# A change to a kernel

A Trainium2 kernel in raw Bass. Each change is traced through the code before it is run; then its result is given, and at the end why.

## The inputs

From the reference program:

~~~python
kernel_name = 'mk_gps_d2_gnn_r16_e6b60b'
~~~

The reference program's inputs, by name, type and shape:

~~~text
x: float32 [6250, 256]
src: int32 [100000]
dst: int32 [100000]
edge_attr_10: float32 [100000, 10]
edge_attr_4: float32 [100000, 4]
L0_gnn_W1: float32 [256, 1024]
L0_gnn_b1: float32 [1024]
L0_gnn_gamma: float32 [1024]
L0_gnn_beta: float32 [1024]
L0_gnn_W2: float32 [1024, 256]
L0_gnn_b2: float32 [256]
L0_mix_w_norm1: float32 [256]
L0_mix_w_qkv: float32 [256, 768]
L0_mix_w_out: float32 [256, 256]
L0_mix_b_out: float32 [256]
L0_mix_w_norm2: float32 [256]
L0_ffn_router_w1: float32 [256, 128]
L0_ffn_router_b1: float32 [128]
L0_ffn_router_w2: float32 [128, 6]
L0_ffn_router_b2: float32 [6]
L0_ffn_expert_w1: float32 [6, 256, 256]
L0_ffn_expert_b1: float32 [6, 256]
L0_ffn_expert_w2: float32 [6, 256, 256]
L0_ffn_expert_b2: float32 [6, 256]
L0_ffn_expert_w3: float32 [6, 256, 256]
L0_ffn_expert_b3: float32 [6, 256]
L1_gnn_w_00_0: float32 [64, 64]
L1_gnn_w_11_0: float32 [64, 64]
L1_gnn_w_01_1: float32 [64, 64]
L1_gnn_w_10_1: float32 [64, 64]
L1_gnn_fc_w1: float32 [10, 64]
L1_gnn_fc_w2: float32 [64, 1]
L1_mix_Wqkv: float32 [1536, 256]
L1_mix_Wout: float32 [256, 512]
L1_mix_bout: float32 [256]
L1_ffn_Wr: float32 [256, 8]
L1_ffn_br: float32 [8]
L1_ffn_W1: float32 [8, 256, 512]
L1_ffn_b1: float32 [8, 512]
L1_ffn_W2: float32 [8, 512, 256]
L1_ffn_b2: float32 [8, 256]
L1_ffn_gamma: float32 [256]
L1_ffn_beta: float32 [256]
~~~

## The kernel

This version passes the check below. Parts that the changes do not touch are left out, as marked.

~~~python
from contextlib import ExitStack
import concourse.bass as bass
from concourse import mybir
F32 = mybir.dt.float32
I32 = mybir.dt.int32
U32 = mybir.dt.uint32
ALU = mybir.AluOpType
ACT = mybir.ActivationFunctionType
AX = mybir.AxisListType.X
ds = bass.ds
N, D, E = 6250, 256, 100000
P = 128
TN = 125
# ... lines 14 to 18 left out
GE = 2 * TN
NG = E // GE
RR = 100
RU = E // RR
ST = RU // TN
# ... lines 24 to 27 left out
H1, HD1 = 8, 64
# ... lines 29 to 34 left out
    def done(self, ins, name):
        assert self.names[self.at % len(self.names)] == name, (self.names, self.at, name)
        self.at += 1
        ins.then_inc(self.sem, 1)
    def wait(self, eng, i, name):
        value = i * len(self.names) + self.names.index(name) + 1
        if not isinstance(value, int) or value > 0:
            eng.wait_ge(self.sem, value)
# ... lines 43 to 47 left out
    def wait(self, eng, u, h):
        value = 16 * self.per * (h + 1)
        if not isinstance(value, int) or value > 0:
            eng.wait_ge(self.sems[u], value)
def pipeline(eng, n, stages, unroll=2):
    deepest = max(lag for _, lag in stages)
    steps = n + deepest
    first = deepest + unroll
    def one(s, k=None):
        for fn, lag in stages:
            i = s - lag
            if k is not None:
                fn(k * unroll + i, i % unroll, k + i // unroll)
            elif 0 <= i < n:
                fn(i, i % unroll, i // unroll)
# ... lines 63 to 73 left out
def gps_kernel(nc, A, out):
# ... lines 75 to 90 left out
        def sb(self, name, shape, dt=F32):
            return self.ctx.enter_context(nc.sbuf_tensor(f"{self.name}_{name}", shape, dt))
# ... lines 93 to 95 left out
        def steps(self, name, *names):
            return Steps(self.sem(name), *names)
        def landing(self, name, slots, per=1):
            return Landing([self.sem(f"{name}{u}") for u in range(slots)], per)
    def sb(name, shape, dt=F32):
        return top.enter_context(nc.sbuf_tensor(name, shape, dt))
# ... lines 102 to 107 left out
    with top:
# ... lines 109 to 112 left out
        neg_half = sb("neg_half", [P, 16])
# ... lines 114 to 128 left out
        idx_d = scratch("idx_d", (P, RR * ST), I32)
# ... lines 130 to 132 left out
        base_d = scratch("base_d", (1, NG), I32)
        flag_d = scratch("flag_d", (1, 1), I32)
# ... lines 135 to 137 left out
        s_held = {engine: sem(f"held_{engine}") for engine in ("DVE", "PE", "Pool")}
        with nc.Block() as block:
            @block.gpsimd
            def _(e):
# ... lines 142 to 145 left out
                e.memset(neg_half[:, :], -0.5).then_inc(s_const, 1)
# ... lines 147 to 155 left out
        with Phase("p0") as ph:
            raw_i = ph.sb("raw_i", [RR, 2, RU], I32)
            raw_f = ph.sb("raw_f", [RR, 2, RU])
            idx = ph.sb("idx", [TN, RR, ST], I32)
            dst = ph.sb("dst", [TN, NG, 2])
            base = ph.sb("base", [TN, NG])
            base_i = ph.sb("base_i", [1, NG], I32)
            rel = ph.sb("rel", [TN, NG, 2])
            ok = ph.sb("ok", [TN, NG, 2])
            left = ph.sb("left", [TN, NG, 2])
            bad = ph.sb("bad", [TN, 1])
            flag = ph.sb("flag", [1, 1], I32)
            s_in, s_f, s_t, s_c, s_b, s_x, s_g, s_out = (ph.sem(n) for n in
                                                         ("in", "f", "t", "c", "b", "x", "g", "out"))
            with nc.Block() as block:
                @block.sync
                def _(e):
                    for k, name in enumerate(("src", "dst")):
                        e.dma_start(raw_i[:, k, :], A[name].rearrange("(r u) -> r u", u=RU)).then_inc(s_in, 16)
                    e.wait_ge(s_x, 1)
                    e.dma_start(idx_d[0:TN, :], idx[:, :, :].rearrange("p r s -> p (r s)")).then_inc(s_out, 16)
                    e.dma_start(rel_d[0:TN, :], rel[:, :, :].rearrange("p g j -> p (g j)")).then_inc(s_out, 16)
                    e.dma_start(left_d[0:TN, :], left[:, :, :].rearrange("p g j -> p (g j)")).then_inc(s_out, 16)
                    e.dma_start(base_d[:, :], base_i[:, :]).then_inc(s_out, 16)
                    e.dma_start(flag_d[:, :], flag[:, :]).then_inc(s_out, 16)
                    e.wait_ge(s_out, 5 * 16)
                @block.tensor
                def _(e):
                    e.wait_ge(s_f, 2)
                    for k in range(2):
                        for s in range(ST):
                            at = (s % 4) * RR
                            mm = e.transpose(ps[0:TN, 2 * k + s // 4, at:at + RR],
                                             raw_f[:, k, s * TN:(s + 1) * TN], ident[0:RR, 0:RR])
                    mm.then_inc(s_t, 1)
                    e.wait_ge(s_c, 4)
                    e.matmul(ps[0:TN, 4, 0:NG], ones[0:1, 0:TN], dst[0:1, :, 0],
                             start=True, stop=True).then_inc(s_b, 1)
                    e.wait_ge(s_g, 1)
                    e.matmul(ps[0:1, 5, 0:1], bad[:, :], ones[0:TN, 0:1], start=True, stop=True).then_inc(s_b, 1)
                @block.vector
                def _(e):
                    e.wait_ge(s_in, 32)
                    for k in range(2):
                        e.tensor_copy(raw_f[:, k, :], raw_i[:, k, :]).then_inc(s_f, 1)
                    e.wait_ge(s_t, 1)
                    for k, to in enumerate((idx[:, :, :], dst[:, :, :].rearrange("p (r q) j -> p r (q j)", r=RR))):
                        for b in range(2):
                            e.tensor_copy(to[:, :, 4 * b:4 * b + 4],
                                          ps[0:TN, 2 * k + b, 0:4 * RR].rearrange("p (s r) -> p r s", s=4))\
                             .then_inc(s_c, 1)
                    box = [0]
                    s_v = ph.sem("v")
                    def step(ins):
                        chained(e, ins, s_v, box)
                    e.wait_ge(s_b, 1)
                    step(e.tensor_scalar(base[:, :], ps[0:TN, 4, 0:NG], 0.0, float(N), ALU.max, ALU.min))
                    step(e.tensor_copy(base_i[:, :], base[0:1, :]))
                    e.wait_ge(s_c, 4)
                    wide = base[:, :].unsqueeze(2).broadcast_to([TN, NG, 2])
                    step(e.tensor_tensor(rel[:, :, :], dst[:, :, :], wide, ALU.subtract))
                    step(e.tensor_scalar(left[:, :, :], rel[:, :, :], 0.0, None, ALU.is_ge))
                    step(e.scalar_tensor_tensor(ok[:, :, :], rel[:, :, :], float(WIN), left[:, :, :],
                                                ALU.is_lt, ALU.mult))
                    step(e.scalar_tensor_tensor(rel[:, :, :], rel[:, :, :], 1.0, ok[:, :, :], ALU.add, ALU.mult))
                    step(e.tensor_scalar(rel[:, :, :], rel[:, :, :], -1.0, None, ALU.add))
                    step(e.tensor_scalar(ok[:, :, :], ok[:, :, :], -1.0, 1.0, ALU.mult, ALU.add))
                    e.tensor_reduce(bad[:, :], ok[:, :, :].rearrange("p g j -> p (g j)"), AX, ALU.add).then_inc(s_g, 1)
                    step(e.scalar_tensor_tensor(left[:, :, :], dst[:, :, :], 1.0, ok[:, :, :], ALU.add, ALU.mult))
                    step(e.tensor_scalar(left[:, :, :], left[:, :, :], -1.0, None, ALU.add))
                    e.wait_ge(s_b, 2)
                    step(e.tensor_copy(flag[:, :], ps[0:1, 5, 0:1]))
                    e.sem_inc(s_x, 1)
        class Rider:
            def __init__(self, period, end=None, **stages):
                self.period, self.end, self.stages = period, end, stages
            def on(self, e, engine, turn):
                def every(fn):
                    def stage(i, u, h):
                        if u % self.period == 0:
                            fn(e, h * (turn // self.period) + u // self.period, u // self.period, h)
                    return stage
                return [(every(fn), lag) for fn, lag in self.stages.get(engine, ())]
        def sum_edges(name, rows_d, weighted, add, riders=()):
            UG = 4
            TURN = 4 * UG if riders else 2 * UG
            def groups(e, engine, stages):
# ... lines 243 to 250 stand in the diff
            parts = 4 if weighted else 1
            with Phase(name) as ph:
                idx = ph.sb("idx", [TN, RR, ST], I32)
# ... lines 254 to 260 stand in the diff
                    wt = ph.sb("wt", [TN, NG, 2, 4])
                    hotw = ph.sb("hotw", [TN, HS, 2, 4, WIN])
                start = ph.sb("start", [TN, 1])
# ... lines 264 to 270 stand in the diff
                def make_hot(e, pair, u):
                    return e.tensor_tensor(hot[:, u, :, :],
                                           iota[0:TN, 0:width].unsqueeze(1).broadcast_to([TN, 2, width]),
                                           pair.unsqueeze(2).broadcast_to([TN, 2, width]), ALU.is_equal)
                def make_weighted(e, w_pair, u):
                    return [e.tensor_tensor(hotw[:, u, j, :, :],
                                            hot[:, u, j, :].unsqueeze(1).broadcast_to([TN, 4, WIN]),
                                            w_pair[:, j, :].unsqueeze(2).broadcast_to([TN, 4, WIN]), ALU.mult)
                            for j in range(2)]
                def sums(e, b, u, slot):
                    for c in range(DC):
                        for j in range(2):
                            lhs = got[:, slot + j, c * P:(c + 1) * P]
                            if weighted:
                                at, n = (0, 4 * WIN) if c == 0 else (4 * WIN, 3 * WIN)
                                rhs = hotw[:, u, j, :, :].rearrange("p k w -> p (k w)")[:, c * WIN:4 * WIN]
                            else:
                                at, n, rhs = c * P, P, hot[:, u, j, :]
                            mm = e.matmul(ps[:, b, at:at + n], lhs, rhs, start=(j == 0), stop=(j == 1))
                    return mm
                with nc.Block() as block:
                    @block.sync
                    def _(e):
                        loads = [(idx[:, :, :].rearrange("p r s -> p (r s)"), idx_d[0:TN, :]),
                                 (rel[:, :, :].rearrange("p g j -> p (g j)"), rel_d[0:TN, :]),
                                 (base[:, :], base_d), (flag[:, :], flag_d)]
                        if weighted:
                            loads.append((wt[:, :, :, :].rearrange("p g j k -> p (g j k)"), w_d[0:TN, :]))
                        for dst, src in loads:
                            e.dma_start(dst, src).then_inc(s_in, 16)
                        e.wait_ge(s_in, 16 * len(loads))
                        groups(e, "sync", [])
                        for rider in riders:
                            if rider.end:
                                rider.end(e)
                        if not weighted:
                            e.dma_start(w1[:, :, :], chunked(A["L0_gnn_W1"])).then_inc(s_w1, 16)
                    @block.scalar
                    def _(e):
                        groups(e, "scalar", [])
                    @block.gpsimd
                    def _(e):
# ... lines 313 to 329 stand in the diff
                        e.wait_ge(s_in, 16 * (4 + weighted))
                        def prepare(i, u, h):
                            summed.wait(e, i - HS, "sums")
                            ready.done(make_hot(e, rel[:, ds(i, 1), :].rearrange("p g j -> p (g j)"), u % HS), "hot")
                            if weighted:
                                ready.wait(e, i, "hot")
                                both = make_weighted(e, wt[:, ds(i, 1), :, :].rearrange("p g j k -> p (g j) k"), u % HS)
                                ready.done(both[1], "hotw")
                        def accumulate(i, u, h):
                            at = e.value_load(base[0:1, ds(i, 1)], min_val=0, max_val=N)
                            summed.wait(e, i, "sums")
                            added.wait(e, i - 1, "add")
                            added.done(add(e, at, u % BANKS), "add")
                        groups(e, "vector", [(prepare, 0), (accumulate, HS - 1)])
                    @block.tensor
                    def _(e):
                        def group(i, u, h):
                            slot = 2 * (u % UG)
                            landed.wait(e, slot, h)
                            landed.wait(e, slot + 1, h)
                            ready.wait(e, i, "hotw" if weighted else "hot")
                            added.wait(e, i - BANKS, "add")
                            summed.done(sums(e, u % BANKS, u % HS, slot), "sums")
                        groups(e, "tensor", [(group, 0)])
                NW = (N + WIN - 1) // WIN
                s_l, s_rows, s_hot, s_sum, s_add = (ph.sem(n) for n in ("l", "rows", "hot", "sum", "add"))
                s_idx, s_pe, s_dve, s_chain = (ph.sem(n) for n in ("idx", "go_pe", "go_dve", "chain"))
                with nc.Block() as block:
                    @block.sync
                    def _(e):
                        e.dma_start(rel[:, :, :].rearrange("p g j -> p (g j)"), left_d[0:TN, :]).then_inc(s_l, 16)
                        e.wait_ge(s_l, 16)
                    @block.gpsimd
                    def _(e):
                        some = e.value_load(flag[0:1, 0:1], min_val=0, max_val=E)
# ... lines 365 to 375 stand in the diff
                                    e.sem_clear(s)
                                e.sem_inc(s_pe, 1)
                                e.sem_inc(s_dve, 1)
                    @block.tensor
                    def _(e):
                        some = e.value_load(flag[0:1, 0:1], min_val=0, max_val=E)
                        with e.If(some > 0):
                            with e.Fori(0, NG) as g:
                                e.wait_ge(s_rows, g * 32 + 32)
                                e.sem_inc(s_held["PE"], 1)
                                with e.Fori(0, NW) as w:
                                    e.wait_ge(s_add, w + 1)
                                    e.wait_ge(s_hot, w + 1)
                                    sums(e, 0, 0, 0).then_inc(s_sum, 1)
                                e.wait_ge(s_pe, 1)
                                e.sem_clear(s_pe)
                    @block.vector
                    def _(e):
                        e.wait_ge(s_l, 16)
                        some = e.value_load(flag[0:1, 0:1], min_val=0, max_val=E)
                        links = 3 if weighted else 2
                        with e.If(some > 0):
                            with e.Fori(0, NG) as g:
                                e.memset(start[:, :], -float(WIN)).then_inc(s_chain, 1)
                                with e.Fori(0, NW) as w:
                                    e.wait_ge(s_chain, w * links + 1)
                                    e.tensor_scalar(start[:, :], start[:, :], float(WIN), None, ALU.add)\
                                     .then_inc(s_chain, 1)
                                    e.wait_ge(s_chain, w * links + 2)
                                    e.tensor_scalar(off[:, :], rel[:, ds(g, 1), :].rearrange("p g j -> p (g j)"),
                                                    start[:, 0:1], None, ALU.subtract).then_inc(s_chain, 1)
                                    e.wait_ge(s_chain, w * links + 3)
                                    ins = make_hot(e, off[:, :], 0)
                                    if weighted:
                                        ins.then_inc(s_chain, 1)
                                        e.wait_ge(s_chain, w * links + 4)
                                        ins = make_weighted(
                                            e, wt[:, ds(g, 1), :, :].rearrange("p g j k -> p (g j) k"), 0)[1]
                                    ins.then_inc(s_hot, 1)
                                    e.wait_ge(s_sum, w + 1)
                                    add(e, w * WIN, 0).then_inc(s_add, 1)
                                e.wait_ge(s_dve, 1)
                                e.sem_clear(s_dve)
        with Phase("p1") as ph:
            qT = ph.sb("qT", [P, DC, N])
            kv_acc = ph.sb("kv_acc", [P, DC * P + DC * HD0])
            inner = Phase("p1a")
            xin = inner.sb("xin", [TN, 2, 2, D])
            st = inner.sb("st", [TN, 2, 2, 6])
            mv = inner.sb("mv", [TN, 2, 2, 2])
            pre = inner.sb("pre", [TN, 2, 2, 2])
            rs = inner.sb("rs", [TN, 2, 2, 2])
            xn = inner.sb("xn", [TN, 2, 2, D])
            xr = inner.sb("xr", [TN, 2, 2, D])
            xrT = inner.sb("xrT", [P, 2, DC, BN])
            wqkv = inner.sb("wqkv", [P, DC, 3 * D])
            wn1 = inner.sb("wn1", [P, DC])
            ek = inner.sb("ek", [TN, 2, D])
            rk = inner.sb("rk", [TN, 2, D])
            k1 = inner.sb("k1", [TN, 2, 2, D])
            v1 = inner.sb("v1", [TN, 2, 2, D])
            eq = inner.sb("eq", [P, DC, BN])
            rq = inner.sb("rq", [P, DC, BN])
            s_w = inner.sem("w")
            s_ws = inner.sem("ws")
            x_in = inner.landing("x", 2)
            xn_out = inner.landing("xn", 2)
            stats = inner.steps("stats", "stats0", "stats1", "aggr0", "aggr1", "pre0", "pre1")
            root = inner.steps("root", "root")
            norm = inner.steps("norm", "xn0", "xn1", "xr0", "xr1")
            turn = inner.steps("turn", "xnT", "xrT")
            copied = inner.steps("copied", "cols", "xrT")
            proj = inner.steps("proj", "k", "q")
            acts = inner.steps("acts", "ek", "rk", "v", "eq", "rq")
            feat = inner.steps("feat", "k", "q")
            kvs = inner.steps("kvs", "kv")
            accd = inner.steps("accd", "acc")
            s_z = inner.sem("z")
            with nc.Block() as block:
                @block.sync
# ... lines 456 to 469 left out
                def _(e):
                    def roots(i, u, h):
                        stats.wait(e, i, "pre1")
                        norm.wait(e, i - 2, "xr1")
                        root.done(e.tensor_tensor(rs[:, u, :, :], pre[:, u, :, :],
                                                  neg_half[0:TN, 0:4].rearrange("p (a b) -> p a b", a=2),
                                                  ALU.pow), "root")
                    pipeline(e, NB, [(roots, 0)])
                @block.vector
                def _(e):
# ... lines 480 to 484 left out
                    def stage_stats(i, u, h):
# ... lines 486 to 493 left out
                        root.wait(e, i - 2, "root")
# ... lines 495 to 498 left out
                    def stage_norm(i, u, h):
                        root.wait(e, i, "root")
                        turn.wait(e, i - 2, "xrT")
                        xn_out.wait(e, u, h - 1)
                        for k, dst in enumerate((xn, xr)):
                            for t in range(2):
                                norm.done(e.tensor_scalar(dst[:, u, t, :], xin[:, u, t, :],
                                                          mv[:, u, t, 0:1], rs[:, u, t, k:k + 1],
# ... lines 507 to 662 left out
            def attention():
# ... lines 664 to 666 left out
                zs = inner.steps("zs", "eps", "inv", "qz")
# ... lines 668 to 671 left out
                roots2 = inner.steps("roots", "root")
# ... lines 673 to 691 left out
                def divide(e, i, u, h):
# ... lines 693 to 697 left out
                    zs.done(e.reciprocal(den[:, u, :, :], den[:, u, :, :]), "inv")
                    zs.wait(e, i, "inv")
# ... lines 700 to 712 left out
                def square(e, i, u, h):
# ... lines 714 to 720 left out
                def root(e, i, u, h):
                    msq.wait(e, i, "ms")
                    roots2.done(e.tensor_tensor(rr[:, u:u + 1], ss[:, u:u + 1], neg_half[0:TN, 0:1], ALU.pow), "root")
                def finish(e, i, u, h):
# ... lines 725 to 728 left out
                    roots2.wait(e, i, "root")
                    fin.done(e.scalar_tensor_tensor(hh[:, u, :], hw[:, u, :], rr[:, u:u + 1], hh[:, u, :],
                                                    ALU.mult, ALU.add), "y")
                return dict(sync=[(load, 4), (store, 17)], tensor=[(denominators, 2), (product, 6)],
                            vector=[(divide, 5), (add_xn, 8), (mean_square, 10), (finish, 16)],
                            scalar=[(square, 8)], gpsimd=[(root, 15)]), stored
            def radial_network():
# ... lines 736 to 753 left out
                def hidden(e, i, u, h):
                    copied.wait(e, i, "embT")
                    act.wait(e, i - 1, "silu")
                    for k in range(2):
                        half = slice(k * UU // 2, (k + 1) * UU // 2)
                        mm = e.matmul(ps[0:RR, 4 + k, 0:UU * C1 // 2], embT[:, u % 2, :],
                                      w1b[:, half, :].rearrange("p u c -> p (u c)"), start=True, stop=True)
# ... lines 761 to 774 left out
            def rider(period, parts):
                stages, end = parts
                return Rider(period, end, **stages)
# ... lines 778 to 781 left out
            sum_edges("p3", xn_d, False, add_columns,
                      riders=[rider(NG // NU, radial_network()), rider(NG // (2 * NB), attention())])
# ... lines 784 to 819 left out
        with Phase("p4") as ph:
# ... lines 821 to 830 left out
            with nc.Block() as block:
# ... lines 832 to 893 left out
                def _(e):
                    e.wait_ge(s_p, 1)
                    e.tensor_tensor(tmp[:, 1, :], tmp[:, 0, :], neg_half[:, 0:HC], ALU.pow).then_inc(s_p, 1)
# ... lines 897 to 908 left out
        class RowNorm:
            def __init__(self, ph, name, writes, tiles=2):
# ... lines 911 to 914 left out
                self.rs = ph.sb(f"{name}_rs", [TN, 2, tiles])
                self.stats = ph.steps(f"{name}_stats", *(f"stats{t}" for t in range(tiles)), *(f"aggr{t}" for t in range(tiles)),
                                      "pre")
                self.root = ph.steps(f"{name}_root", "root")
# ... lines 919 to 931 left out
            def roots(self, e, i, u):
                self.stats.wait(e, i, "pre")
                self.root.done(e.tensor_tensor(self.rs[:, u, :], self.pre[:, u, :], neg_half[0:TN, 0:self.tiles],
                                               ALU.pow), "root")
            def scaled(self, e, u, t, dst, src):
                return e.tensor_scalar(dst, src, self.mv[:, u, t, 0:1], self.rs[:, u, t:t + 1],
# ... lines 938 to 955 left out
        with Phase("p5") as ph:
# ... lines 957 to 979 left out
            with nc.Block() as block:
# ... lines 981 to 1058 left out
                def _(e):
                    pipeline(e, NB, [(lambda i, u, h: ln.roots(e, i, u), 0)])
                @block.vector
                def _(e):
# ... lines 1063 to 1076 left out
                    def f1_of(i, u, h):
                        ln.root.wait(e, i, "root")
# ... lines 1079 to 1088 left out
        with Phase("p5r") as ph:
# ... lines 1090 to 1101 left out
            with nc.Block() as block:
                @block.vector
                def _(e):
# ... lines 1105 to 1115 left out
                    step(e.reciprocal(big[:, :], big[:, :]))
# ... lines 1117 to 1123 left out
                    step(e.reciprocal(gate[:, :, 0], big[:, :]))
# ... lines 1125 to 1134 left out
        with Phase("p6") as ph:
# ... lines 1136 to 1157 left out
            with nc.Block() as block:
# ... lines 1159 to 1175 left out
                def at_block(when, fn):
                    def stage(m, u, h):
                        if u % NE == when:
                            fn(h * 2 + u // NE, u // NE, h)
                    return stage
                def experts(e, stages):
                    pipeline(e, NB * NE, stages, unroll=2 * NE)
# ... lines 1183 to 1260 left out
                def _(e):
                    pipeline(e, NB, [(lambda i, u, h: ln.roots(e, i, u), 0)])
                @block.vector
                def _(e):
                    def current(i, u, h):
                        mixed.wait(e, i * NE - NE - 1, "t1")
                        wturn.wait(e, i - 2, "t")
                        cur.done(e.tensor_copy(wcur[:, u, :, :], routes[:, ds(i * 2, 2), :]), "w")
                    def begin(i, u, h):
                        bias3.wait(e, i, "b3")
                        x_in.wait(e, u, h)
                        x_out.wait(e, u, h - 1)
                        init.done(e.tensor_tensor(acc[:, u, :, :], ps[0:TN, 7, :].rearrange("p (t f) -> p t f", t=2),
                                                  x1[:, u, :, :], ALU.add), "x1")
                    def weigh(m, u, h):
                        b = u // NE
                        if u % NE == 0:
                            init.wait(e, h * 2 + b, "x1")
                        else:
                            mixed.wait(e, m - 1, "t1")
                        up[2].wait(e, m, "mm")
                        for t in range(2):
                            mixed.done(e.scalar_tensor_tensor(acc[:, b, t, :], ps[0:TN, 4 + u % 2, t * D:(t + 1) * D],
                                                              wcur[:, b, t, u % NE:u % NE + 1], acc[:, b, t, :],
                                                              ALU.mult, ALU.add), f"t{t}")
                    def row_stats(i, u, h):
                        mixed.wait(e, i * NE + NE - 1, "t1")
                        ln.row_stats(e, i, u, acc[:, u, :, :])
                    def normed(i, u, h):
                        ln.root.wait(e, i, "root")
                        turn.wait(e, i - 2, "turn")
                        m_out.wait(e, u, h - 1)
                        for t in range(2):
                            ln.norm.done(ln.scaled(e, u, t, xm[:, u, t, 0:MUL], acc[:, u, t, 0:MUL]), f"s{t}")
                            ln.norm.done(ln.scaled(e, u, t, xm[:, u, t, MUL:D].rearrange("p (m i) -> p i m", m=3),
                                                   acc[:, u, t, MUL:D].rearrange("p (i m) -> p i m", m=3)), f"v{t}")
                    experts(e, [(at_block(NE - 1, normed), 5), (weigh, LC), (at_block(NE - 1, row_stats), LC),
                                (at_block(0, begin), 2), (at_block(0, current), 0)])
        p6w.__exit__(None)
        layer0.close()
        SL = 6
        layer1 = ExitStack()
        msg = layer1.enter_context(nc.sbuf_tensor("msg", [P, SL, NPAD], F32))
        INNER = H1 * HD1
        IC = INNER // P
        acc = layer1.enter_context(nc.sbuf_tensor("acc", [P, IC, P], F32))
        p7 = Phase("p7")
        wkv = p7.sb("wkv", [P, DC, 2 * INNER])
        means = p7.sb("means", [P, DC * 2 * H1])
        xmT = p7.sb("xmT", [P, DC, TN])
        sq = p7.sb("sq", [TN, 2 * H1, HD1])
        v1 = p7.sb("v1", [TN, INNER])
        k1 = p7.sb("k1", [TN, INNER])
        ms = p7.sb("ms", [TN, 2, 2 * H1])
        pr = p7.sb("pr", [TN, 2, H1])
        rs = p7.sb("rs", [TN, 2, H1])
        s_w, s_p, s_mz = (p7.sem(n) for n in ("w", "p", "msg_zero"))
        with nc.Block() as block:
            @block.sync
            def _(e):
                e.dma_start(wkv[:, :, :], chunked(A["L1_mix_WkvT"])).then_inc(s_w, 16)
                e.wait_ge(s_w, 16)
            @block.vector
            def _(e):
                e.memset(msg[:, 0:1, :], 0.0).then_inc(s_mz, 1)
                e.memset(acc[:, :, :], 0.0).then_inc(s_p, 1)
                e.wait_ge(s_w, 16)
                heads = wkv[:, :, :].rearrange("p c (h d) -> p (c h) d", d=HD1)
                e.tensor_reduce(means[:, :], heads, AX, ALU.add).then_inc(s_p, 1)
                e.wait_ge(s_p, 2)
                e.scalar_tensor_tensor(heads, means[:, :].unsqueeze(2).broadcast_to([P, DC * 2 * H1, HD1]),
                                       -1.0 / HD1, heads, ALU.mult, ALU.add).then_inc(s_p, 1)
            @block.gpsimd
            def _(e):
                e.memset(msg[:, 1:3, :], 0.0).then_inc(s_mz, 1)
                e.wait_ge(s_mz, 2 + SL - 3)
                e.wait_ge(s_p, 3)
            @block.scalar
            def _(e):
                for k in range(3, SL):
                    e.activation(msg[:, k, :], iota[:, 0:1].broadcast_to([P, NPAD]), ACT.Copy).then_inc(s_mz, 1)
        def kv_products():
            K, V, DOTS = (4, 7), 5, 6
            x_in = p7.landing("x", 1)
            proj = p7.steps("proj", "k", "v")
# ... lines 1346 to 1351 stand in the diff
            def load(e, i, u, h):
                proj.wait(e, i - 1, "v")
                x_in.start(e.dma_start(xmT[:, :, :],
                                       xmT_d[ds(h, 1), :, :].rearrange("b p (c t n) -> (b p) c t n", c=DC, t=2)
                                       [:, :, u, :]), 0)
            def project(e, i, u, h):
                x_in.wait(e, 0, i)
                for bank, name, at in ((K[u], "k", 0), (V, "v", INNER)):
                    if name == "k":
                        kn.wait(e, i - 2, "k")
                    else:
                        squares.wait(e, i - 1, "copy")
                    for c in range(DC):
                        mm = e.matmul(ps[0:TN, bank, :], xmT[:, c, :], wkv[:, c, at:at + INNER],
                                      start=(c == 0), stop=(c == DC - 1))
                    proj.done(mm, name)
            def square(e, i, u, h):
                sizes.wait(e, i - 1, "sum")
                dots.wait(e, i - 1, "dots")
                for q, bank, name in ((0, K[u], "k"), (H1, V, "v")):
                    proj.wait(e, i, name)
                    squares.done(e.activation(sq[:, q:q + H1, :].rearrange("p h d -> p (h d)"), ps[0:TN, bank, :],
                                              ACT.Square), name)
                squares.done(e.activation(v1[:, :], ps[0:TN, V, :], ACT.Copy), "copy")
            def size(e, i, u, h):
                squares.wait(e, i, "v")
                root.wait(e, i - 2, "root")
                sizes.done(e.tensor_reduce(ms[:, u, :], sq[:, :, :], AX, ALU.add), "sum")
                sizes.wait(e, i, "sum")
                sizes.done(e.tensor_scalar(ms[:, u, :], ms[:, u, :], 1.0 / HD1, 1e-5, ALU.mult, ALU.add), "mean")
                sizes.wait(e, i, "mean")
                sizes.done(e.tensor_tensor(pr[:, u, :], ms[:, u, 0:H1], ms[:, u, H1:2 * H1], ALU.mult), "prod")
# ... lines 1384 to 1392 stand in the diff
                                        ps[0:TN, K[u], :].rearrange("p (h d) -> p h d", h=H1),
                                        rs[:, u, :].unsqueeze(2).broadcast_to([TN, H1, HD1]), ALU.mult), "k")
            def products(e, i, u, h):
                kn.wait(e, i, "k")
                squares.wait(e, i, "copy")
                accd.wait(e, i - 1, "acc")
                for j in range(IC):
                    js = slice(j * P, (j + 1) * P)
                    mm = e.matmul(ps[:, DOTS, js], v1[:, js], k1[:, js], start=True, stop=True)
                dots.done(mm, "dots")
            def accumulate(e, i, u, h):
                dots.wait(e, i, "dots")
                accd.wait(e, i - 1, "acc")
# ... lines 1406 to 1412 stand in the diff
                return e.tensor_tensor(to, to, source, ALU.add)
            sums = ps[:, bank, 0:7 * WIN].rearrange("p (k n) -> p k n", k=7)
            add(msg[:, 0:5, ds(at, WIN)], sums[:, 0:5, :])
            add(msg[0:MUL, 5:6, ds(at, WIN)], sums[0:MUL, 5:6, :])
            return add(msg[MUL:P, 5:6, ds(at, WIN)], sums[MUL:P, 6:7, :])
        sum_edges("p8", xm_d, True, add_messages, riders=[kv_products()])
        p7.__exit__(None)
        p7f = Phase("p7f")
        mix1 = p7f.sb("mix1", [P, DC, D])
        wq = p7f.sb("wq", [P, IC, D])
        wo = p7f.sb("wo", [P, IC, D])
        a1 = p7f.sb("a1", [P, IC, D])
        same = p7f.sb("same", [P, P])
        s_w, s_z, s_f, s_m = (p7f.sem(n) for n in ("w", "z", "f", "m"))
        with nc.Block() as block:
            @block.sync
            def _(e):
                e.dma_start(wq[:, :, :], chunked(A["L1_mix_Wq"])).then_inc(s_w, 16)
                e.dma_start(wo[:, :, :], chunked(A["L1_mix_WoutT"])).then_inc(s_w, 16)
                e.wait_ge(s_w, 32)
            @block.gpsimd
            def _(e):
                e.memset(same[:, :], 0.0).then_inc(s_z, 1)
                e.wait_ge(s_z, 1)
                for q in range(2):
                    qs = slice(q * HD1, (q + 1) * HD1)
                    e.memset(same[qs, qs], 1.0 / N).then_inc(s_z, 1)
            @block.tensor
            def _(e):
                e.wait_ge(s_w, 32)
                e.wait_ge(s_f, 1)
                for j in range(IC):
                    mm = e.matmul(ps[:, 6 + j // 2, (j % 2) * D:(j % 2 + 1) * D], acc[:, j, :], wo[:, j, :],
                                  start=True, stop=True)
                mm.then_inc(s_m, 1)
                e.wait_ge(s_f, 2)
                for c in range(DC):
                    for j in range(IC):
                        mm = e.matmul(ps[:, 0, c * D:(c + 1) * D], wq[:, j, c * P:(c + 1) * P], a1[:, j, :],
                                      start=(j == 0), stop=(j == IC - 1))
                mm.then_inc(s_m, 1)
            @block.vector
            def _(e):
                e.wait_ge(s_z, 3)
                e.tensor_tensor(acc[:, :, :], acc[:, :, :], same[:, :].unsqueeze(1).broadcast_to([P, IC, P]),
                                ALU.mult).then_inc(s_f, 1)
                e.wait_ge(s_m, 1)
                e.tensor_copy(a1[:, :, :], ps[:, 6:8, :].rearrange("p b (k n) -> p (b k) n", k=2)).then_inc(s_f, 1)
                e.wait_ge(s_m, 2)
                e.tensor_copy(mix1[:, :, :], ps[:, 0, :].rearrange("p (c n) -> p c n", c=DC)).then_inc(s_f, 1)
                e.wait_ge(s_f, 3)
        with Phase("p9") as ph:
            wm = ph.sb("wm", [P, SL, D])
            parts = ph.sb("parts", [P, 4, MUL])
            bout = ph.sb("bout", [TN, D])
            mt = ph.sb("mt", [P, 2, SL, TN])
            xmT = ph.sb("xmT", [P, 2, DC, TN])
            x2 = ph.sb("x2", [TN, 2, D])
            xb = ph.sb("xb", [TN, 2, D])
            x3 = ph.sb("x3", [TN, 2, D])
            f3 = ph.sb("f3", [TN, 2, D])
            f3T = ph.sb("f3T", [P, 2, DC, TN])
            fsum = ph.sb("fsum", [P, DC, 2 * NB])
            s_w, s_z, s_p, s_o = (ph.sem(n) for n in ("w", "z", "p", "o"))
            x_in = ph.landing("xi", 2, 2)
            x_out, f_out, t_out = (ph.landing(n, 2) for n in ("xo", "fo", "to"))
            fixed = ph.steps("fixed", "msg")
            rows = ph.steps("rows", "rows")
            sums3 = ph.steps("sums", "xb", "x3")
            ln = RowNorm(ph, "ln", ("f",), tiles=1)
            turn = ph.steps("turn", "turn")
            copied = ph.steps("copied", "c0", "c1")
            ALPHA = (2.0 * MUL) ** -0.5 / 4.0
            LO, HI = slice(0, MUL), slice(MUL, 2 * MUL)
            W00, W11, W01, W10 = range(4)
            MAPS = [(0, LO, W01, 1.0, 1), (0, HI, W11, 3.0 ** -0.5, 0),
                    (1, LO, W00, 1.0, 0), (1, HI, W10, 1.0, 1),
                    (2, LO, W01, 1.0, 2), (3, LO, W01, 1.0, 3),
                    (4, LO, W10, 1.0, 2), (4, HI, W10, 1.0, 3),
                    (5, LO, W11, 3.0 ** -0.5, 0), (5, HI, W11, 3.0 ** -0.5, 0)]
            def tile_of(dram, i):
                return dram[ds(i * TN, TN), :]
            with nc.Block() as block:
                @block.sync
                def _(e):
                    for k, name in enumerate(("00_0", "11_0", "01_1", "10_1")):
                        for half in (LO, HI):
                            e.dma_start(parts[half, k, :], A[f"L1_gnn_w_{name}"]).then_inc(s_w, 16)
# ... lines 1501 to 1523 left out
                def _(e):
                    e.memset(wm[:, :, :], 0.0).then_inc(s_z, 1)
                    e.wait_ge(s_z, 1)
                    pipeline(e, 2 * NB, [(lambda i, u, h: ln.roots(e, i, u), 0)])
# ... lines 1528 to 1561 left out
                def _(e):
                    e.wait_ge(s_z, 1)
                    e.wait_ge(s_w, 9 * 16)
                    for slot, half, k, factor, m in MAPS:
                        to = wm[half, slot, 0:MUL] if m == 0 else wm[half, slot, MUL + m - 1:D:3]
                        e.tensor_scalar(to, parts[half, k, :], ALPHA * factor, None, ALU.mult).then_inc(s_p, 1)
# ... lines 1568 to 1576 left out
                    def f3_of(i, u, h):
                        ln.root.wait(e, i, "root")
# ... lines 1579 to 1584 left out
        with Phase("p11") as ph:
# ... lines 1586 to 1608 left out
            chosen = router.sb("chosen", [1, 2], I32)
# ... lines 1610 to 1612 left out
            with nc.Block() as block:
# ... lines 1614 to 1655 left out
                def _(e):
# ... lines 1657 to 1659 left out
                    def softmax(k):
# ... lines 1661 to 1665 left out
                        step(e.reciprocal(one[:, :], one[:, :]))
# ... lines 1667 to 1676 left out
                    step(e.reciprocal(lg[:, :], lg[:, :]))
# ... lines 1678 to 1688 left out
                    step(e.reciprocal(gate[:, 0:1], one[:, :]))
# ... lines 1690 to 1716 left out
            with nc.Block() as block:
# ... lines 1718 to 1769 left out
                def _(e):
                    pipeline(e, NB, [(lambda i, u, h: ln.roots(e, i, u), 0)])
                @block.vector
                def _(e):
# ... lines 1774 to 1785 left out
                    def finish(i, u, h):
                        x_in.wait(e, u, h)
                        y_out.wait(e, u, h - 1)
                        ln.root.wait(e, i, "root")
# ... lines 1790 to 1821 left out
~~~

## The check

Each version is built for the chip and then run in the instruction-level simulator with its race detector on. The run must end, and the outputs must be finite and agree with the reference within bounds. A version can fail by a data race, a semaphore race, a deadlock, NaN or inf, wrong values, a read of memory that it has not written, or a refusal by the build. The simulator fills memory that was never written with NaN and refuses most reads of bytes that still belong to an earlier tile. The race detector takes semaphore waits and drains, with what follows from them, as order. Queue order serves between TensorE's matmuls and transposes, except in the row-tile case below; on another engine it does not order a compute instruction's write after an earlier compute instruction's read, whatever the distance. It also counts as data races, when nothing orders them, two engines on one PSUM bank and 32-partition quadrant, reads included; two matmuls from different row tiles of one tiling mode into one bank and quadrant; and two Pool instructions in which different Q7 cores both read or both write the same 16 partitions, the cores being counted from each operand's start partition. A wait on an engine's compute instruction covers its earlier compute instructions. Most reads of SBUF or PSUM bytes last written under another tensor's name are refused, padding included.

## Change 1, to the kernel above

~~~diff
--- before.py
+++ after.py
@@ -243,8 +243,16 @@
                 own = [(lambda i, u, h, fn=fn: fn(i, u % (2 * UG), h * (TURN // UG) + u // UG), lag)
                        for fn, lag in stages]
                 beside = [stage for rider in riders for stage in rider.on(e, engine, TURN)]
-                if own or beside:
+                if engine == "gpsimd":
+                    unrolled(own + beside)
+                elif own or beside:
                     pipeline(e, NG, own + beside, unroll=TURN)
+            def unrolled(stages):
+                for s in range(NG + max(lag for _, lag in stages)):
+                    for fn, lag in stages:
+                        i = s - lag
+                        if 0 <= i < NG:
+                            fn(i, i % TURN, i // TURN)
             HS = 4
             BANKS = 4
             width = WIN if weighted else P
@@ -254,7 +262,7 @@
                 rel = ph.sb("rel", [TN, NG, 2])
                 base = ph.sb("base", [1, NG], I32)
                 flag = ph.sb("flag", [1, 1], I32)
-                now = ph.sb("now", [TN, 2, 2 * UG], I32)
+                now = ph.sb("now", [TN, 2], I32)
                 got = ph.sb("got", [TN, 2 * UG, D])
                 hot = ph.sb("hot", [TN, HS, 2, width])
                 if weighted:
@@ -264,7 +272,6 @@
                 off = ph.sb("off", [TN, 2])
                 s_in, s_z = ph.sem("in"), ph.sem("z")
                 landed = ph.landing("got", 2 * UG)
-                put = ph.steps("put", "idx")
                 ready = ph.steps("ready", *(("hot", "hotw") if weighted else ("hot",)))
                 summed = ph.steps("summed", "sums")
                 added = ph.steps("added", "add")
@@ -313,17 +320,13 @@
                         e.wait_ge(s_in, 16 * (4 + weighted))
                         def gather(i, u, h):
                             summed.wait(e, i - UG, "sums")
-                            half = u // UG
-                            if u % UG == 0:
-                                flat = idx[:, :, :].rearrange("p r s -> p (r s)")
-                                put.done(e.tensor_copy(now[:, half, :], flat[:, ds(h * 2 * UG, 2 * UG)]), "idx")
-                                put.wait(e, h, "idx")
                             e.sem_inc(s_held["Pool"], 1)
+                            edge_cols = idx[:, :, :].rearrange("p r s -> p (r s)")
                             for j in range(2):
-                                slot = 2 * (u % UG) + j
+                                slot, g = 2 * (i % UG) + j, 2 * i + j
                                 landed.start(e.indirect_dma_start(
                                     got[:, slot, :], None, rows_d,
-                                    bass.IndirectOffsetOnAxis(ap=now[:, half, slot:slot + 1], axis=0)), slot)
+                                    bass.IndirectOffsetOnAxis(ap=edge_cols[:, g:g + 1], axis=0)), slot)
                         groups(e, "gpsimd", [(gather, 0)])
                     @block.vector
                     def _(e):
@@ -365,11 +368,11 @@
                         with e.If(some > 0):
                             with e.Fori(0, NG) as g:
                                 flat = idx[:, :, :].rearrange("p r s -> p (r s)")
-                                e.tensor_copy(now[:, 0, 0:2], flat[:, ds(g * 2, 2)]).then_inc(s_idx, 1)
+                                e.tensor_copy(now[:, :], flat[:, ds(g * 2, 2)]).then_inc(s_idx, 1)
                                 e.wait_ge(s_idx, 1)
                                 for j in range(2):
                                     e.indirect_dma_start(got[:, j, :], None, rows_d, bass.IndirectOffsetOnAxis(
-                                        ap=now[:, 0, j:j + 1], axis=0)).then_inc(s_rows, 16)
+                                        ap=now[:, j:j + 1], axis=0)).then_inc(s_rows, 16)
                                 e.sem_inc(s_add, 1)
                                 e.wait_ge(s_add, NW + 1)
                                 for s in (s_idx, s_hot, s_sum, s_add, s_chain):
@@ -1346,6 +1349,7 @@
             squares = p7.steps("sq", "k", "v", "copy")
             sizes = p7.steps("sizes", "sum", "mean", "prod")
             root = p7.steps("root", "root")
+            inverse = p7.steps("inverse", "inv")
             kn = p7.steps("kn", "k")
             dots = p7.steps("dots", "dots")
             accd = p7.steps("accd", "acc")
@@ -1384,9 +1388,11 @@
             def roots(e, i, u, h):
                 sizes.wait(e, i, "prod")
                 kn.wait(e, i - 2, "k")
-                root.done(e.tensor_tensor(rs[:, u, :], pr[:, u, :], neg_half[0:TN, 0:H1], ALU.pow), "root")
+                root.done(e.activation(rs[:, u, :], pr[:, u, :], ACT.Sqrt), "root")
             def scale_k(e, i, u, h):
                 root.wait(e, i, "root")
+                inverse.done(e.reciprocal(rs[:, u, :], rs[:, u, :]), "inv")
+                inverse.wait(e, i, "inv")
                 squares.wait(e, i, "k")
                 dots.wait(e, i - 1, "dots")
                 kn.done(e.tensor_tensor(k1[:, :].rearrange("p (h d) -> p h d", h=H1),
@@ -1406,7 +1412,7 @@
                 flat = acc[:, :, :].rearrange("p j d -> p (j d)")
                 accd.done(e.tensor_tensor(flat, flat, ps[:, DOTS, :], ALU.add), "acc")
             return Rider(NG // (2 * NB), None, sync=[(load, 0)], tensor=[(project, 5), (products, 13)],
-                         scalar=[(square, 5)], gpsimd=[(roots, 14)],
+                         scalar=[(square, 5), (roots, 14)],
                          vector=[(size, 9), (scale_k, 15), (accumulate, 16)])
         def add_messages(e, at, bank):
             def add(to, source):
~~~

### Trace

1. Hunks in order.
   - `groups`: the gpsimd engine leaves `pipeline` for a new fully unrolled `unrolled(own + beside)`; the loop indices become Python ints.
   - `now` shrinks from `[TN, 2, 2 * UG]` to `[TN, 2]`; the semaphore `put` goes.
   - `gather`: the copy into `now` and its wait go; the gather offsets become `edge_cols[:, g:g + 1]`, a column of `idx`, with `g = 2 * i + j`.
   - Fallback loop: `now[:, :]` and `now[:, j:j + 1]` follow the new shape.
   - `kv_products`: a new semaphore `inverse`; `roots` becomes `ACT.Sqrt`; `scale_k` gains an in-place reciprocal on `rs`.
   - Rider: `roots` moves from `gpsimd=[(roots, 14)]` to `scalar=[(square, 5), (roots, 14)]`.

2. Does `unrolled` visit the same work in the same order? E = 100000 and GE = 250, so NG = 400. Both riders present means TURN = 16. At step s it calls each `fn(i, i % TURN, i // TURN)` in list order.
   - The own-wrapper turns this into u % 8 and `h * (TURN // UG) + u // UG`, which is i // 4: for i = 0 it is 0, for i = 203 (u = 11, h = 12) it is 48 + 2 = 50, for i = 399 (u = 15, h = 24) it is 96 + 3 = 99.
   - The order matches `one`. `max(lag ...)` has at least (gather, 0). In p3 the `root` stage of `attention` runs with lag 15 and int indices, which `Steps.wait` accepts. Any gpsimd stage of `radial_network` is in left-out lines.

3. Do the new offsets name the same edges? The old column was 8 * (i // 4) + 2 * (i % 4) + j, which is 2i + j. For i = 203, j = 1: 400 + 6 + 1 = 407, and 2 * 203 + 1 = 407. The last is 799, and `idx` has RR * ST = 100 * 8 = 800 columns. The operand stays an I32 `[TN, 1]`, and gathers issued from GpSimd are where the Trainium skill (DMA page) puts indirect DMAs.

4. Who writes `idx` before the first gather? The sync block loads it with `idx_d` and increments `s_in`; the gpsimd body keeps `e.wait_ge(s_in, 16 * (4 + weighted))`, the full count of the four or five loads. Nothing in the printed phase rewrites `idx`. The removed copy ordered only `now`, and no printed line still waits on `put`. The reuse of `got` is still guarded: slot `2 * (i % UG) + j` equals the old slot, after `summed.wait(e, i - UG, "sums")`.

5. Fallback: `now[:, :]` is `[TN, 2]` and so is `flat[:, ds(g * 2, 2)]`. The gathers follow `e.wait_ge(s_idx, 1)`, and the next overwrite follows `e.wait_ge(s_add, NW + 1)`, past the additions that use the rows. No new hazard there.

6. Is the new root arithmetic legal and ordered? `pr` is a product of means plus 1e-5, so positive. Sqrt and then reciprocal gives the power -0.5, the route that the ScalarE page of the Trainium skill names. Both operands are fp32 `[TN, H1]` in SBUF. `roots` waits for `prod` and for `kn` of i - 2 before overwriting `rs[:, u, :]`. The reciprocal follows `root.wait(e, i, "root")`, and the multiply follows `inverse.wait(e, i, "inv")`. `size` still guards `pr` and `ms` with `root.wait(e, i - 2, "root")`. Data order on these bytes is closed.

7. What does sharing ScalarE do to the order of the stages? The period is `NG // (2 * NB)`. p9 walks 2 * NB tiles of TN = 125 rows over N = 6250, so 2 * NB = 50 and the period is 8. `load` agrees: turn // period = 2 matches its `t=2` axis.
   - A rider item m runs at the step where s - lag = 8m. On scalar, `square(m)` is therefore at s = 8m + 5 and `roots(m)` at s = 8m + 14.
   - Scalar queue: s = 5 `square(0)`; s = 13 `square(1)`; s = 14 `roots(0)`; s = 21 `square(2)`; s = 22 `roots(1)`.
   - The lag difference is 9 against a period of 8, so `square(m + 1)` is issued before `roots(m)`.

8. Can `square(1)` finish without `roots(0)`? Its first lines are `sizes.wait(e, i - 1, "sum")` and `dots.wait(e, i - 1, "dots")`.
   - The first, with i = 1, needs `sum` of item 0, issued by vector at step 9 after `squares.wait(e, i, "v")`; `square(0)` supplies that, so it passes.
   - The second needs value 0 * 1 + 0 + 1 = 1 on `dots`, incremented only by `products(0)`, whose first wait is `kn.wait(e, i, "k")`.
   - `kn` for item 0 is incremented by `scale_k(0)` on vector at s = 15, after `root.wait(e, i, "root")` with i = 0.
   - `root` is now incremented only by `roots(0)`, on scalar at s = 14, behind `square(1)`.

   The chain closes on itself: `square(1)` waits for `products(0)`, that for `scale_k(0)`, that for `roots(0)`, and `roots(0)` sits behind `square(1)` on one queue. The Trainium skill (PSUM page) calls the ScalarE queue strict FIFO, so the later instruction cannot pass the blocked one.

9. Could some other path break the circle? Negative indices exempt waits only where the value is not positive; item -1 exempts `square(0)`, but item 0's value is 1. No other printed line increments `dots`, `kn` or `root`. In the earlier form `roots(0)` was on gpsimd, whose stage at step 14 waited only for `prod` and `kn` of i - 2, so scalar blocked in `square(1)` did no harm. Loop shape does not alter the order either: s = 13 and s = 14 follow each other whether unrolled or inside a loop body.

10. What else stops? Vector reaches `scale_k(0)` at step 15 and blocks on `root`. Tensor blocks in `products(0)` at step 13, so `sums` stops after group 13. Gpsimd then blocks at gather 18, which needs `sums` of 14. All four engines stand still in p8, after p3 has run its own stages.

11. Weighing: the gather rewrite, the smaller `now` and the sqrt with reciprocal close on the printed lines. The move of `roots` onto scalar behind `square` makes a circular wait on the second rider item of p8, on every schedule. No race or value fault ranks before it in the printed code. The forecast is a deadlock: the run stops with ScalarE held at `dots.wait(e, i - 1, "dots")`.

Verdict before the run: it deadlocks (chance of passing: 3 in 100).

### Result

The version deadlocked.

~~~text
DeadlockException: Deadlock detected!
simulate(): machine quiescent with 6 timeline(s) still parked — deadlock:
  Core 0: ACT waits for PE, PE waits for DVE, DVE waits for ACT.
  The program has branches, so an instruction said to be still to come may never run.
  Core 0: ACT is stuck at I-10642 (EventSemaphore, just before kernel.py:1377): p7_dots (Sem116) is 0 and must be >= 1. PE I-16296 (Matmult, kernel.py:1407) would add 1, but comes 4 instructions after I-16292, where PE is stuck; 5 more instructions would add to it.
  Core 0: PE is stuck at I-16292 (EventSemaphore, just before kernel.py:1407): p7_kn (Sem115) is 0 and must be >= 1. DVE I-14419 (TensorTensor, kernel.py:1398) would add 1, but comes 2 instructions after I-14416, where DVE is stuck; 5 more instructions would add to it.
  Core 0: DVE is stuck at I-14416 (Reciprocal, kernel.py:1394): p7_root (Sem113) is 0 and must be >= 1. ACT I-10648 (Activation, kernel.py:1391) would add 1, but comes 5 instructions after I-10642, where ACT is stuck; 5 more instructions would add to it.
  Core 0: SP is stuck at I-19061 (FusedRegOps, just before kernel.py:1358): p7_proj (Sem110) is 4 and must be >= 6. PE I-16364 (Matmult, kernel.py:1369) would add 1, but comes 55 instructions after I-16292, where PE is stuck; 7 more instructions would add to it.
  Core 0: PL is stuck at I-10886 (EventSemaphore, just before kernel.py:327): p8_summed (Sem129) is 14 and must be >= 15. PE I-16304 (Matmult, kernel.py:296) would add 1, but comes 10 instructions after I-16292, where PE is stuck; 33 more instructions would add to it.
~~~

## Trying a fix

Steps 7 and 8 found it: ACT is held in `square(1)` with `p7_dots` 0, PE needs `p7_kn` 1, DVE needs `p7_root` 1, and the `Sqrt` at line 1391 lies 5 instructions behind ACT's wait. A scalar lag of 12 puts `roots(m)` at 8m + 12, before `square(m + 1)` at 8m + 13.

~~~diff
--- before.py
+++ after.py
@@ -1413,5 +1413,5 @@
                 accd.done(e.tensor_tensor(flat, flat, ps[:, DOTS, :], ALU.add), "acc")
             return Rider(NG // (2 * NB), None, sync=[(load, 0)], tensor=[(project, 5), (products, 13)],
-                         scalar=[(square, 5), (roots, 14)],
+                         scalar=[(square, 5), (roots, 12)],
                          vector=[(size, 9), (scale_k, 15), (accumulate, 16)])
         def add_messages(e, at, bank):
~~~

`roots(m)` now needs only `prod` of m, issued by vector at 8m + 9 after `square(m)`, and `kn` of m - 2, issued at 8m - 1. Neither depends on `square(m + 1)`, so the circle opens. `scale_k` and the guards on `pr` and `rs` keep their waits. The remaining risk is a later fault of the unrolled gathers, of the square root or of the final loop steps, hidden until now; the printed waits show none. Chance of passing: 89 in 100.

The patched version passed the check.

The pass confirms that `roots` at lag 12 opens the circle, and that the unrolled gathers and Sqrt with reciprocal hold together in the simulator; no run tested them alone, and the patched version was not run on a chip. The patch cures the fault and adds no wait. It gives up two steps of slack between `size` and `roots`.

## Why change 1 failed

The deciding rule comes from code and page together: a wait holds its queue, and the PSUM page of the Trainium skill calls ScalarE's queue strict FIFO. A stage that releases another must therefore not be issued behind it on that queue. Before the change, `gpsimd=[(roots, 14)]` kept the two stages on separate queues. The hang page lists unsatisfiable semaphore waits as a cause, so a chip would hang too (not run).

The trace in hindsight. Right outcome by the right cause. Steps 7 and 8 decided it, and both hold.

Step 6 is wrong in one detail: it says that the ScalarE page names the route of Sqrt and then reciprocal, but for `Rsqrt` that page gives VectorE's reciprocal first and the `Sqrt` ACTIVATE after it. Both orders give the power -0.5, so the forecast does not change.

Step 10 counts four engines and leaves out SP, which the message shows parked as well: `load(3)` needs `v` of item 2, the value 6, and only items 0 and 1 had been projected.

Step 2 left the gpsimd stages of `radial_network` open, and step 7 rests the period on an NB inferred from p9. The patched version keeps the unrolled gathers and the Sqrt with reciprocal, so those are settled in the simulator only.

To carry over. When a pipeline stage moves onto an engine that already runs another stage of the same rider, compare the lag difference with the rider's period. If it exceeds the period, or equals it while the earlier stage stands first in the list, the next item's earlier stage is issued first, so check whether that stage waits on anything downstream of the moved one.
